# A change to a kernel

A Trainium2 kernel in raw Bass. Each change is traced through the code before it is run; then its result is given, and at the end why.

## The inputs

From the reference program:

~~~python
kernel_name = 'mk_metaformer_d4_conv_nchw256_r4_406051'
~~~

The reference program's inputs, by name, type and shape:

~~~text
x: float32 [8, 64, 16, 16]
L0_conv_Wq: float32 [64, 64]
L0_conv_bq: float32 [64]
L0_conv_Wk: float32 [64, 64]
L0_conv_bk: float32 [64]
L0_conv_Wv: float32 [128, 64]
L0_conv_bv: float32 [128]
L0_conv_Wf: float32 [64, 64]
L0_conv_bf: float32 [64]
L0_conv_bn_gamma: float32 [64]
L0_conv_bn_beta: float32 [64]
L0_conv_bn_mean: float32 [64]
L0_conv_bn_var: float32 [64]
L0_ffn_router_w: float32 [8, 64]
L0_ffn_w1: float32 [8, 64, 64]
L0_ffn_b1: float32 [8, 64]
L0_ffn_w2: float32 [8, 64, 64]
L0_ffn_b2: float32 [8, 64]
L1_conv_qkv_w: float32 [192, 64]
L1_conv_qkv_b: float32 [192]
L1_conv_fc_w: float32 [4, 4]
L1_conv_fc_b: float32 [4]
L1_conv_ln_g: float32 [16]
L1_conv_ln_b: float32 [16]
L1_conv_proj_w: float32 [64, 64]
L1_conv_proj_b: float32 [64]
L1_ffn_gate_w: float32 [64, 16]
L1_ffn_gate_b: float32 [16]
L1_ffn_w1: float32 [16, 64, 128]
L1_ffn_w2: float32 [16, 64, 128]
L1_ffn_w3: float32 [16, 128, 64]
L2_conv_phi_w: float32 [24, 256]
L2_conv_phi_b: float32 [24]
L2_conv_rms_w: float32 [256]
L2_conv_alpha_pre: float32 [1]
L2_conv_alpha_post: float32 [1]
L2_conv_alpha_res: float32 [1]
L2_conv_conv_w: float32 [64, 64, 3, 3]
L2_conv_conv_b: float32 [64]
L2_ffn_router_w: float32 [8, 64]
L2_ffn_w1: float32 [8, 64, 64]
L2_ffn_b1: float32 [8, 64]
L2_ffn_w2: float32 [8, 64, 64]
L2_ffn_b2: float32 [8, 64]
L3_conv_codebook: float32 [256, 64]
L3_ffn_gate_w: float32 [64, 8]
L3_ffn_gate_b: float32 [8]
L3_ffn_W1: float32 [8, 64, 128]
L3_ffn_b1: float32 [8, 128]
L3_ffn_W2: float32 [8, 128, 64]
L3_ffn_b2: float32 [8, 64]
~~~

## The kernel

This version passes the check below. Parts that the changes do not touch are left out, as marked.

~~~python
import concourse.bass as bass
from concourse import mybir
from contextlib import ExitStack
B, C, H, W = 8, 64, 16, 16
P = 128
NT = B * H * W // P
HALF = NT // 2
NPIX = H * W
DILS = (1, 2, 4, 8)
PADX = 8
CODES = 256
EPS_C, EPS_T = 1e-6, 1e-5
MOE = [dict(E=8, D2=64, act="gelu", skip=True, norm=True, swiglu=False),
       dict(E=16, D2=128, act="silu", skip=False, norm=True, swiglu=True),
       dict(E=8, D2=64, act="gelu", skip=True, norm=True, swiglu=False),
       dict(E=8, D2=128, act="gelu", skip=False, norm=False, swiglu=False)]
PACKS = {
    "c0": [("wqkv", P, 256), ("xT", P, NT * C), ("bqkv", P, 256), ("ident", P, P), ("headmask", P, 128),
           ("headmean", P, P), ("blockmask", P, 16)],
    "c1": [("xR", P, NT * C), ("wf", P, 64), ("bf", P, 64), ("bng", P, 64), ("bnb", P, 64),
           ("bnm", P, 64), ("bnv", P, 64)],
    "r": [("rw0", P, 8), ("rw1", P, 16), ("rw2", P, 8), ("rw3", P, 8), ("gb1", P, 16), ("gb3", P, 8),
# ... lines 23 to 33 left out
STAGED = ("m0", "m1", "m2", "m3")
WSCALE = 64.0
CSCALE = 16.0
SPLIT = [("c0", "wqkv"), ("r", "rw0"), ("m0", "w1_0"), ("m0", "w2_0"), ("l1", "qkvw"), ("r", "rw1"), ("m1", "w1_1"),
         ("m1", "wu_1"), ("m1", "w2_1"), ("l2", "convw"), ("r", "rw2"), ("m2", "w1_2"), ("m2", "w2_2"), ("l2", "cbT"),
         ("r", "rw3"), ("m3", "w1_3"), ("m3", "w2_3")]
HALF_PACK = [("identh", P, P), ("rowshift", P, 3 * P), ("sel0", 16, 4 * P), ("sel1", 32, 16 * P), ("sel3", 16, 8 * P)]
def pack_columns(spec):
    at, where = 0, {}
    for name, rows, cols in spec:
        where[name] = (at, rows, cols)
        at += cols
    return where, at
def metaformer(nc: bass.Bass, dram, codebook, out):
    fp32, fp16, i32, u32 = mybir.dt.float32, mybir.dt.float16, mybir.dt.int32, mybir.dt.uint32
    ALU = mybir.AluOpType
    ACT = mybir.ActivationFunctionType
    AX = mybir.AxisListType.X
    ctx = ExitStack()
    with ctx:
        def sb(name, shape, dt=fp32):
            return ctx.enter_context(nc.sbuf_tensor(name, shape, dt))
        def sem(name):
            return ctx.enter_context(nc.semaphore(name))
        packs, K = {}, {}
        kvx_mem = sb("kvx_mem", [P, 3 * (NT + 2 * PADX) * 2 * C])
# ... lines 60 to 73 left out
        WH, WL = {}, {}
# ... lines 75 to 78 left out
        res = sb("res", [P, NT, C])
# ... lines 80 to 90 left out
        big = sb("big", [P, 2 * 2304])
# ... lines 92 to 107 left out
        q1 = sb("q1", [P, NT, C])
        kvx = kvx_mem[:, :].rearrange("p (r x a c) -> p r x a c", r=3, a=2, c=C)
# ... lines 110 to 117 left out
        fx = sb("fx", [P, NT, C])
# ... lines 119 to 139 left out
        rp = sb("rp", [P, NT, 16])
        rk = sb("rk", [P, NT, 16])
        o1 = sb("o1", [P, NT, 16])
        o2 = sb("o2", [P, NT, 16])
        rm = [sb(f"rm{i}", [P, NT]) for i in range(6)]
        c2 = sb("c2", [P, NT, 32], fp16)
        cT = sb("cT", [32, NT * P], fp16)
        b2s = sb("b2s", [16, 2, 64], fp16)
        b2f = sb("b2f", [16, 64])
        DEPTH, LAG = 4, 3
        g = sb("g", [P, DEPTH, 512])
        u = big[:, 0:DEPTH * 512].rearrange("p (a c) -> p a c", a=DEPTH)
        gw = big[:, DEPTH * 512:2 * DEPTH * 512].rearrange("p (a c) -> p a c", a=DEPTH)
        gh, gl = (a[:, :, :].rearrange("p t c -> p (t c)").bitcast(fp16).rearrange("p (a c) -> p a c", a=DEPTH)
                  for a in (q1, fx))
        bank = [ctx.enter_context(nc.psum_tensor(f"bank{i}", [P, 512], fp32)) for i in range(8)]
        loaded = {pk: sem("loaded_" + pk) for pk in packs}
        S = {n: sem(n) for n in (
            "vec_step src_ready high_ready low_ready halves_T chan_act chan_vec wsplit_high wsplit "
            "consts_set qkv_out qkv_in sq_ready qk_normed q_T q_chan kv_out kv_sq "
            "kvn_out heads_ready gate_out gmax_ready gexp_ready gated wf_in wf_out "
            "logits_out sub_ready exp_ready comb_ready comb_T comb_act comb_vec b2_ready "
            "h_out act_out branch_in cb_out weighted unit_high unit_low_vec unit_low_pool second_out acc_in "
            "pool_step guess_ready rstd_ready kv1_out kv1_in shift_out shift_in att_sub att_exp stk_ready mix_set mix_out pb_out pbias_in "
# ... lines 164 to 167 left out
        chunks = 4
        SPL = ["ln0", "ln1", "ln2", "stk", "fln", "ln3", "ln4", "ln5", "ln6", "ln7"]
        TRN = [x for x in SPL if x != "ln4"]
        units = [m["E"] * m["D2"] // P for m in MOE]
        first_unit = [chunks * sum(units[:m]) for m in range(4)]
        def tiles(h, i, k):
            return slice(2 * i + h, 2 * (i + k) + h - 1, 2)
        def low_on_pool(m, k):
            return MOE[m]["swiglu"] or k % 2 == 1
        def lows(m, k, pool):
            before = sum(low_on_pool(a, b) == pool for a in range(m) for b in range(chunks * units[a]))
            return before + sum(low_on_pool(m, b) == pool for b in range(k + 1))
        AFTER_MOE = ("ln2", "ln4", "ln6")
        def chunk_before(m, k, steps):
            c, left = divmod(k - LAG - steps, units[m])
            return c - 1 if left == 0 and 1 <= c < chunks and m < 3 else None
        @block.sync
        def _(sp):
            for pk in ("c0", "r", "m1", "l2", "m3"):
                sp.dma_start(packs[pk], dram[pk]).then_inc(loaded[pk], 16)
            for c in range(chunks):
                sp.wait_ge(S["acc_in"], 3 * chunks + c + 1)
                t = slice(4 * c, 4 * c + 4)
                sp.dma_start(out[:, t, :], res[:, t, :]).then_inc(S["stored"], 16)
            sp.wait_ge(S["stored"], 16 * chunks)
        @block.gpsimd
        def _(pool):
            nc.gpsimd.memset(ones[:, :], 1.0).then_inc(S["consts_set"], 1)
            nc.gpsimd.memset(zrow[:, :], 0.0).then_inc(S["consts_set"], 1)
            for n, (pk, name) in enumerate(SPLIT):
                pool.wait_ge(loaded[pk], 16)
                nc.gpsimd.tensor_scalar(K[name], K[name], WSCALE, 1.0, ALU.mult, ALU.mult)\
                    .then_inc(S["wsplit_high"], 1)
                pool.wait_ge(S["wsplit_high"], 2 * n + 1)
                nc.gpsimd.tensor_copy(WH[name], K[name]).then_inc(S["wsplit_high"], 1)
                pool.wait_ge(S["wsplit_high"], 2 * n + 2)
                nc.gpsimd.tensor_tensor(WL[name], K[name], WH[name], ALU.subtract).then_inc(S["wsplit"], 1)
            pool.wait_ge(S["wsplit"], len(SPLIT))
            pool.wait_ge(S["kv_out"], 1)
            pool.wait_ge(S["halves_T"], 4)
            nc.gpsimd.memset(kvx_mem[:, :], 0.0).then_inc(S["pads_set"], 1)
            steps = [0]
            def pseq(ins):
                steps[0] += 1
                ins.then_inc(S["pool_step"], 1)
                pool.wait_ge(S["pool_step"], steps[0])
            def newton(m, c):
                t = slice(4 * c, 4 * c + 4)
                y, x, w = rstd[:, t], veps[:, t], newt[:, t]
                pool.wait_ge(S["guess_ready"], 3 * m + c + 1)
                for i in range(3):
                    pseq(nc.gpsimd.tensor_tensor(w, y, y, ALU.mult))
                    pseq(nc.gpsimd.tensor_tensor(w, w, x, ALU.mult))
                    pseq(nc.gpsimd.tensor_scalar(w, w, -0.5, 1.5, ALU.mult, ALU.add))
                    last = nc.gpsimd.tensor_tensor(y, y, w, ALU.mult)
                    if i < 2:
                        pseq(last)
                last.then_inc(S["rstd_ready"], 1)
            def unit_lows(m):
                for k in range(chunks * units[m] + LAG + 1):
                    c = chunk_before(m, k, 1)
                    if c is not None:
                        newton(m, c)
                    if k < chunks * units[m] and low_on_pool(m, k):
                        n = first_unit[m] + k
                        pool.wait_ge(S["unit_high"], n + 1)
                        nc.gpsimd.tensor_tensor(gl[:, n % DEPTH, :], gw[:, n % DEPTH, :], gh[:, n % DEPTH, :],
                                                ALU.subtract).then_inc(S["unit_low_pool"], 1)
            for m in range(3):
                unit_lows(m)
            for x in range(NT):
                pool.wait_ge(S["idx_ready"], x + 1)
                nc.gpsimd.indirect_dma_start(
                    out=zq[:, x, :], out_offset=None, in_=codebook,
                    in_offset=bass.IndirectOffsetOnAxis(ap=ix8[:, x, 0:1], axis=0)).then_inc(S["gathered"], 16)
            unit_lows(3)
        @block.scalar
        def _(act):
            for pk in ("c1", "half", "m0", "l1", "m2"):
                act.dma_start(packs[pk], dram[pk]).then_inc(loaded[pk], 16)
            def high(name, c, src=xn):
                act.wait_ge(S["src_ready"], chunks * SPL.index(name) + c + 1)
                nc.scalar.activation(xt[:, 4 * c:4 * c + 4, 0, :], src[:, 4 * c:4 * c + 4, :], ACT.Copy)\
                    .then_inc(S["high_ready"], 1)
            def split(name):
                src = {"stk": stk, "fln": fx}.get(name, xn)
                for c in range(3 if name in AFTER_MOE else 0, chunks):
                    high(name, c, src)
                if name in TRN:
                    act.wait_ge(S["halves_T"], 2 * TRN.index(name) + 1)
                    nc.scalar.activation(xs[:, 0:1024], bank[6][:, :].bitcast(fp16), ACT.Copy)\
                        .then_inc(S["chan_act"], 1)
            def moe(m):
                cfg = MOE[m]
                E = cfg["E"]
                act.wait_ge(S["sub_ready"], m + 1)
                nc.scalar.activation(rp[:, :, 0:E], rl[:, :, 0:E], ACT.Exp).then_inc(S["exp_ready"], 1)
                act.wait_ge(S["comb_T"], 2 * m + 1)
                nc.scalar.activation(cT[0:2 * E, 0:1024], bank[4][0:2 * E, :].bitcast(fp16), ACT.Copy)\
                    .then_inc(S["comb_act"], 1)
                N = chunks * units[m]
                for k in range(N + LAG + 1):
                    n = first_unit[m] + k
                    c = chunk_before(m, k, 3)
                    if c is not None:
                        high(f"ln{2 * m + 2}", c)
                    if k < N:
                        act.wait_ge(S["h_out"], n + 1)
                        if n >= DEPTH:
                            act.wait_ge(S["second_out"], n - DEPTH + 1)
                        if cfg["swiglu"]:
                            nc.scalar.activation(g[:, n % DEPTH, :], bank[k % 2][:, :], ACT.Silu, scale=1 / WSCALE)\
                                .then_inc(S["act_out"], 1)
                        else:
                            nc.scalar.activation(g[:, n % DEPTH, :], bank[k % 4][:, :], ACT.Gelu,
                                                 bias=K[f"b1_{m}"][:, k % units[m]:k % units[m] + 1],
                                                 scale=1 / WSCALE).then_inc(S["act_out"], 1)
                    if 1 <= k <= N:
                        act.wait_ge(S["weighted"], n)
                        nc.scalar.activation(gh[:, (n - 1) % DEPTH, :], gw[:, (n - 1) % DEPTH, :], ACT.Copy)\
                            .then_inc(S["unit_high"], 1)
            split("ln0")
            act.wait_ge(S["qkv_in"], 8)
            nc.scalar.activation(big[:, 0:2048].rearrange("p (t c) -> p t c", c=P), qkv[:, :, 0:P], ACT.Square)\
                .then_inc(S["sq_ready"], 1)
            for j in range(2):
                act.wait_ge(S["q_T"], j + 1)
                nc.scalar.activation(qC[:, 4 * j:4 * j + 4, :], bank[6 + j][:, :], ACT.Copy)\
                    .then_inc(S["q_chan"], 1)
            act.wait_ge(S["gmax_ready"], 1)
            for j in range(4):
                nc.scalar.activation(eg[:, j, :], bank[2 + j // 2][:, 256 * (j % 2):256 * (j % 2) + 256], ACT.Exp,
                                     bias=small[:, 4 + j:5 + j], scale=1.0 / 128,
                                     accum_out=small[:, 8 + j:9 + j]).then_inc(S["gexp_ready"], 1)
            split("ln1")
            act.wait_ge(loaded["r"], 16)
            moe(0)
            split("ln2")
            act.wait_ge(S["pads_set"], 1)
            for n in range(8):
                i, r = n // 2, 2 * (n % 2)
                act.wait_ge(S["shift_out"], n + 1)
                for kv in range(2):
                    nc.scalar.activation(kvx[:, r, PADX:PADX + NT, kv, 16 * i:16 * i + 16],
                                         bank[n][:, :].rearrange("p (x a c) -> p x a c", a=2, c=16)[:, :, kv, :],
                                         ACT.Copy).then_inc(S["shift_in"], 1)
            act.wait_ge(S["att_sub"], 1)
            nc.scalar.activation(le[:, :, :, :, :], lg[:, :, :, :, :], ACT.Exp, scale=8 ** -0.5)\
                .then_inc(S["att_exp"], 1)
            split("stk")
            act.wait_ge(S["cent_ready"], 1)
            nc.scalar.activation(fq[:, :, :], fx[:, :, :], ACT.Square).then_inc(S["fsq_ready"], 1)
            split("fln")
            split("ln3")
            moe(1)
            split("ln4")
            for x in range(NT):
                if x == 8:
                    act.wait_ge(S["cz_ready"], 1)
                    nc.scalar.activation(hx[:, 8:24], co[:, 8:24], ACT.Exp).then_inc(S["ce_ready"], 1)
                    nc.scalar.activation(hx[:, 0:8], co[:, 0:8], ACT.Exp, scale=-1.0).then_inc(S["ce_ready"], 1)
                act.wait_ge(S["stack_T"], x + 1)
                nc.scalar.activation(stack[:, :, x, :], bank[2 + x % 4][:, 0:3 * P].rearrange("p (r t) -> p r t", r=3),
                                     ACT.Copy).then_inc(S["stack_act"], 1)
            split("ln5")
            moe(2)
            split("ln6")
            act.wait_ge(S["zz_ready"], 1)
            for x in range(NT):
                if x >= 2:
                    act.wait_ge(S["dot_in"], x - 1)
                nc.scalar.activation(zc[:, x % 2, :], cc, ACT.Identity, bias=zz[:, x:x + 1])\
                    .then_inc(S["zc_ready"], 1)
# ... lines 341 to 343 left out
        def _(dve):
            V = nc.vector
            steps = [0]
            def seq(ins):
                steps[0] += 1
                ins.then_inc(S["vec_step"], 1)
                dve.wait_ge(S["vec_step"], steps[0])
            def bc(ap, n):
                return ap.unsqueeze(len(ap.shape)).broadcast_to(list(ap.shape) + [n])
            def row(ap, n):
                return ap.unsqueeze(1).broadcast_to([ap.shape[0], n] + list(ap.shape[1:]))
            def guess(dst, src, n):
                bits = seed[:, 0:n]
                seq(V.tensor_scalar(bits, src.bitcast(i32), 1, None, ALU.arith_shift_right))
                return V.tensor_scalar(dst.bitcast(i32), bits, -1.0, float(0x5F3759DF), ALU.mult, ALU.add)
            def rsqrt(dst, src, n):
                seq(guess(dst, src, n))
                bits = seed[:, 0:n]
                tmp = bits.bitcast(fp32)
                for _ in range(3):
                    seq(V.scalar_tensor_tensor(tmp, dst, -0.5, dst, ALU.mult, ALU.mult))
                    seq(V.tensor_tensor(tmp, tmp, src, ALU.mult))
                    seq(V.scalar_tensor_tensor(dst, tmp, 1.5, dst, ALU.add, ALU.mult))
            def low(name, c, src=xn):
                t = slice(4 * c, 4 * c + 4)
                dve.wait_ge(S["high_ready"], chunks * SPL.index(name) + c + 1)
                V.tensor_tensor(xt[:, t, 1, :], src[:, t, :], xt[:, t, 0, :], ALU.subtract)\
                    .then_inc(S["low_ready"], 1)
            def split(name):
                src = {"stk": stk, "fln": fx}.get(name, xn)
                for c in range(3 if name in AFTER_MOE else 0, chunks):
                    low(name, c, src)
                if name in TRN:
                    dve.wait_ge(S["halves_T"], 2 * TRN.index(name) + 2)
                    V.tensor_copy(xs[:, 1024:2048], bank[7][:, :].bitcast(fp16)).then_inc(S["chan_vec"], 1)
            def stats(src, x0, x1, eps):
                for x in range(x0, x1):
                    last = V.bn_stats(bst[:, x, :], src[:, x, :])
                seq(last)
                for x in range(x0, x1):
                    last = V.bn_aggr(mv[:, x, :], bst[:, x, :])
                seq(last)
                seq(V.tensor_scalar_add(veps[:, x0:x1], mv[:, x0:x1, 1], eps))
            def normed(src, x0, x1):
                seq(V.tensor_tensor(xn[:, x0:x1, :], src[:, x0:x1, :], bc(mv[:, x0:x1, 0], C), ALU.subtract))
                for x in range(x0, x1, 4):
                    V.tensor_tensor(xn[:, x:x + 4, :], xn[:, x:x + 4, :], bc(rstd[:, x:x + 4], C), ALU.mult)\
                        .then_inc(S["src_ready"], 1)
            def ln(s, src, eps):
                x0 = 12 if f"ln{s}" in AFTER_MOE else 0
                stats(src, x0, NT, eps)
                rsqrt(rstd[:, x0:NT], veps[:, x0:NT], NT - x0)
                normed(src, x0, NT)
                dve.wait_ge(S["src_ready"], chunks * SPL.index(f"ln{s}") + chunks)
                split(f"ln{s}")
            def routing(m):
                cfg = MOE[m]
                E = cfg["E"]
# ... lines 402 to 410 left out
                seq(V.tensor_reduce(mxl, L, AX, ALU.max))
                V.tensor_tensor(L, L, bc(mxl, E), ALU.subtract).then_inc(S["sub_ready"], 1)
                if cfg["skip"]:
                    V.tensor_tensor(base[:, :, :], res[:, :, :], xn[:, :, :], ALU.add)
# ... lines 415 to 438 left out
                seq(V.tensor_scalar_mul(hi, Pb, CSCALE))
                V.scalar_tensor_tensor(lo, Pb, CSCALE, hi, ALU.mult, ALU.subtract).then_inc(S["comb_ready"], 1)
                if f"b2_{m}" in K:
                    seq(V.tensor_scalar_mul(b2s[:, 0, :], K[f"b2_{m}"], WSCALE))
                    V.scalar_tensor_tensor(b2s[:, 1, :], K[f"b2_{m}"], WSCALE, b2s[:, 0, :], ALU.mult, ALU.subtract)\
                        .then_inc(S["b2_ready"], 1)
                dve.wait_ge(S["comb_T"], 2 * m + 2)
                V.tensor_copy(cT[0:2 * E, 1024:2048], bank[5][0:2 * E, :].bitcast(fp16)).then_inc(S["comb_vec"], 1)
            def moe(m):
                cfg = MOE[m]
                routing(m)
                U = units[m]
                N = chunks * U
                for k in range(N + LAG + 1):
                    n = first_unit[m] + k
                    if k < N:
                        dve.wait_ge(S["act_out"], n + 1)
                        src = g[:, n % DEPTH, :]
                        if cfg["swiglu"]:
                            V.tensor_tensor(u[:, n % DEPTH, :], src, bank[2 + k % 2][:, :], ALU.mult)\
                                .then_inc(S["branch_in"], 1)
                            dve.wait_ge(S["branch_in"], k + 1)
                            src = u[:, n % DEPTH, :]
                        dve.wait_ge(S["cb_out"], n + 1)
                        V.tensor_tensor(gw[:, n % DEPTH, :], src, bank[4 + k % 2][:, :], ALU.mult)\
                            .then_inc(S["weighted"], 1)
                    if 1 <= k <= N and not low_on_pool(m, k - 1):
                        dve.wait_ge(S["unit_high"], n)
                        V.tensor_tensor(gl[:, (n - 1) % DEPTH, :], gw[:, (n - 1) % DEPTH, :],
                                        gh[:, (n - 1) % DEPTH, :], ALU.subtract).then_inc(S["unit_low_vec"], 1)
                    c = chunk_before(m, k, 2)
                    if c is not None:
                        dve.wait_ge(S["rstd_ready"], 3 * m + c + 1)
                        normed(res, 4 * c, 4 * c + 4)
                    c = chunk_before(m, k, 4)
                    if c is not None:
                        low(f"ln{2 * m + 2}", c)
                    if k > LAG and (k - LAG) % U == 0:
                        c = (k - LAG) // U - 1
                        dve.wait_ge(S["second_out"], first_unit[m] + U * (c + 1))
                        src = base if cfg["skip"] else res
                        t = slice(4 * c, 4 * c + 4)
                        acc = bank[6 + c % 2][:, :].rearrange("p (t a c) -> p t a c", a=2, c=C)
                        seq(V.scalar_tensor_tensor(res[:, t, :], acc[:, :, 0, :], 1 / (WSCALE * CSCALE), src[:, t, :],
                                                   ALU.mult, ALU.add))
                        V.scalar_tensor_tensor(res[:, t, :], acc[:, :, 1, :], 1 / (WSCALE * CSCALE), res[:, t, :],
                                               ALU.mult, ALU.add).then_inc(S["acc_in"], 1)
                        if c < 3 and m < 3:
                            dve.wait_ge(S["acc_in"], m * chunks + c + 1)
                            stats(res, 4 * c, 4 * c + 4, EPS_C)
                            guess(rstd[:, t], veps[:, t], 4).then_inc(S["guess_ready"], 1)
                dve.wait_ge(S["acc_in"], (m + 1) * chunks)
            dve.wait_ge(loaded["c0"], 16)
            ln(0, K["xT"].rearrange("p (t c) -> p t c", c=C), EPS_C)
            dve.wait_ge(loaded["c1"], 16)
# ... lines 494 to 511 left out
            for a, dst in ((0, q1[:, :, :]), (1, qk[:, :, 1, :])):
                V.tensor_tensor(dst, qk[:, :, a, :], bc(rq[:, :, a], 64), ALU.mult)\
                    .then_inc(S["qk_normed"], 1)
            dve.wait_ge(S["kv_out"], 1)
            seq(V.tensor_tensor(kvm[:, :, :], bank[4][:, :].rearrange("p (j c) -> p j c", c=P),
                                row(K["headmask"], 4), ALU.mult))
# ... lines 518 to 546 left out
                    last = V.scalar_tensor_tensor(res[q, 8 * j:8 * j + 8, :],
                                                  bank[2 * h + j][q, :].rearrange("p (t c) -> p t c", c=C), 0.0,
                                                  xR[q, 8 * j:8 * j + 8, :], ALU.max, ALU.add)
            seq(last)
            dve.wait_ge(loaded["r"], 16)
            ln(1, res, EPS_T)
            moe(0)
            ln(2, res, EPS_C)
            dve.wait_ge(loaded["l1"], 16)
            dve.wait_ge(S["pads_set"], 1)
            seq(V.tensor_tensor(mix[:, :].rearrange("p (t c) -> p t c", c=16),
                                K["fcmask"].rearrange("p (t c) -> p t c", c=16), bc(K["fcrep"], 16), ALU.mult))
            for h in range(2):
                q = slice(64 * h, 64 * h + 64)
                V.tensor_tensor(mix[q, :], mix[q, :], K["ident"][q, 64 * h:64 * h + 64], ALU.add)
            seq(V.tensor_scalar_mul(projs[:, :], K["projw"], K["lng"]))
            for name, a in (("mix", mix[:, :]), ("projs", projs[:, :])):
                seq(V.tensor_scalar_mul(WH[name], a, WSCALE))
                V.scalar_tensor_tensor(WL[name], a, WSCALE, WH[name], ALU.mult, ALU.subtract)\
# ... lines 566 to 569 left out
                src = bank[n % 4][:, 0:384].rearrange("p (t c) -> p t c", c=192)
                V.scalar_tensor_tensor(q1[:, t, :], src[:, :, 0:64], 1 / WSCALE, row(K["qkvb"][:, 0:64], 2),
                                       ALU.mult, ALU.add)
                V.scalar_tensor_tensor(kvx[:, 1, PADX + 2 * n:PADX + 2 * n + 2, :, :].rearrange("p t a c -> p t (a c)"),
                                       src[:, :, 64:192], 1 / WSCALE, row(K["qkvb"][:, 64:192], 2), ALU.mult, ALU.add)\
                    .then_inc(S["kv1_in"], 1)
            dve.wait_ge(S["kv1_in"], 8)
            dve.wait_ge(S["pb_out"], 1)
            V.tensor_tensor(pbias[:, :], bank[4][:, 0:64], K["projb"], ALU.add).then_inc(S["pbias_in"], 1)
            for r in (1, 0, 2):
                for i, d in enumerate(DILS):
                    if r != 1:
                        dve.wait_ge(S["shift_in"], 2 * (2 * i + r // 2) + 2)
                    pr = big[:, 2304 * (i % 2):2304 * (i % 2) + 768].rearrange("p (x s c) -> p x s c", s=3, c=16)
                    for s in range(3):
                        x0 = PADX + (s - 1) * d
                        last = V.tensor_tensor(pr[:, :, s, :], q1[:, :, 16 * i:16 * i + 16],
                                               kvx[:, r, x0:x0 + NT, 0, 16 * i:16 * i + 16], ALU.mult)
                    seq(last)
# ... lines 589 to 593 left out
            seq(V.tensor_reduce(lm[:, :], lg3, AX, ALU.max))
            V.tensor_tensor(lg3, lg3, bc(lm[:, :], 9), ALU.subtract).then_inc(S["att_sub"], 1)
            dve.wait_ge(S["att_exp"], 1)
            seq(V.tensor_reduce(ls[:, :], le3, AX, ALU.add))
# ... lines 598 to 610 left out
            for c in range(chunks):
                q = slice(32 * c, 32 * c + 32)
                V.tensor_tensor(s3[:, q, :], s3[:, q, :], bc(ls[:, q], 8), ALU.mult).then_inc(S["src_ready"], 1)
            dve.wait_ge(S["src_ready"], chunks * SPL.index("stk") + chunks)
            split("stk")
            V.tensor_tensor(base[:, :, :], res[:, :, :], row(pbias[:, :], NT), ALU.add).then_inc(S["stk_ready"], 1)
            dve.wait_ge(S["mix_out"], 1)
            for h in range(2):
# ... lines 619 to 624 left out
            seq(V.tensor_scalar_mul(small[:, :], small[:, :], 1.0 / 16))
            V.tensor_tensor(f3, f3, bc(small[:, :], 16), ALU.subtract).then_inc(S["cent_ready"], 1)
            dve.wait_ge(S["fsq_ready"], 1)
            seq(V.tensor_reduce(veps[:, :], fq[:, :, :].rearrange("p x (t c) -> p (x t) c", c=16), AX, ALU.add))
            seq(V.tensor_scalar(veps[:, :], veps[:, :], 1.0 / 16, 1e-5, ALU.mult, ALU.add))
            rsqrt(rstd[:, :], veps[:, :], 64)
            for c in range(chunks):
                q = slice(16 * c, 16 * c + 16)
                V.tensor_tensor(f3[:, q, :], f3[:, q, :], bc(rstd[:, q], 16), ALU.mult).then_inc(S["src_ready"], 1)
            dve.wait_ge(S["src_ready"], chunks * SPL.index("fln") + chunks)
            split("fln")
            dve.wait_ge(S["proj_out"], 1)
# ... lines 637 to 662 left out
            M = hx[:, 8:24].rearrange("p (a b) -> p a b", b=4)
            MT = hx[:, 8:24].rearrange("p (a b) -> p b a", b=4)
# ... lines 665 to 684 left out
            ln(6, res, EPS_C)
            dve.wait_ge(S["wsplit"], len(SPLIT))
            V.tensor_tensor(cb2, K["cbT"], K["cbT"], ALU.mult).then_inc(S["cb_sq"], 1)
            seq(V.tensor_tensor(fq[:, :, :], xn[:, :, :], xn[:, :, :], ALU.mult))
            V.tensor_reduce(zz[:, :], fq[:, :, :], AX, ALU.add)
            dve.wait_ge(S["dot_out"], 1)
            V.tensor_scalar_mul(cc, bank[5][:, 0:CODES], WSCALE ** -2).then_inc(S["zz_ready"], 1)
            for x in range(NT):
                n, e = x // 2, x % 2
# ... lines 694 to 696 left out
                V.scalar_tensor_tensor(nd[:, e, :], bank[n % 4][:, 256 * e:256 * e + 256], 2.0 / WSCALE,
                                       zc[:, e, :], ALU.mult, ALU.subtract).then_inc(S["dot_in"], 1)
                dve.wait_ge(S["dot_in"], x + 1)
                seq(V.max(mx8[:, x, :], nd[:, e, :]))
# ... lines 701 to 709 left out
        def _(pe):
            T = nc.tensor
            ident = K["ident"]
            def transposed(name):
                for j in range(2):
                    if name in AFTER_MOE:
                        pe.wait_ge(S["acc_in"], chunks * AFTER_MOE.index(name) + 3 + j)
                    for x in range(8):
                        if x % 4 == 0:
                            pe.wait_ge(S["low_ready"], chunks * SPL.index(name) + 2 * j + x // 4 + 1)
                        mm = T.transpose(bank[6 + j][:, :].bitcast(fp16)[:, P * x:P * x + P],
                                         xt[:, 8 * j + x, :, :].rearrange("p a c -> p (a c)"), K["identh"])
                    mm.then_inc(S["halves_T"], 1)
            def chan_ready(name):
                pe.wait_ge(S["chan_act"], TRN.index(name) + 1)
                pe.wait_ge(S["chan_vec"], TRN.index(name) + 1)
            def project(dst, x, name):
                T.matmul(dst, xs[:, P * x:P * x + P], WH[name], start=True, stop=False)
                return T.matmul(dst, xs[:, P * x:P * x + P], WL[name], start=False, stop=True)
            def split_weights(name):
                pe.wait_ge(S["wsplit"], [b for _, b in SPLIT].index(name) + 1)
            def moe(m):
                cfg = MOE[m]
                E, U = cfg["E"], units[m]
                sel = K["sel1" if m == 1 else "sel3" if m == 3 else "sel0"]
                N = chunks * U
                n0 = first_unit[m]
                def first(k):
                    n, c, un = n0 + k, k // U, k % U
                    hb = 2 if cfg["swiglu"] else 4
                    if k >= hb:
                        pe.wait_ge(S["act_out"], n - hb + 1)
                    if cfg["swiglu"] and k >= 2:
                        pe.wait_ge(S["branch_in"], k - 1)
                    x = xs[:, 512 * c:512 * c + 512]
                    names = [(f"w1_{m}", bank[k % hb])] + ([("wu_1", bank[2 + k % 2])] if cfg["swiglu"] else [])
                    for name, dst in names:
                        T.matmul(dst[:, :], WH[name][:, P * un:P * un + P], x, start=True, stop=False)
                        mm = T.matmul(dst[:, :], WL[name][:, P * un:P * un + P], x, start=False, stop=True)
                    mm.then_inc(S["h_out"], 1)
                def spread(k):
                    n, c, un = n0 + k, k // U, k % U
                    if k >= 2:
                        pe.wait_ge(S["weighted"], n - 1)
                    T.matmul(bank[4 + k % 2][:, :], sel[:, P * un:P * un + P], cT[0:2 * E, 512 * c:512 * c + 512],
                             start=True, stop=True).then_inc(S["cb_out"], 1)
                def second(k):
                    n, c, un = n0 + k, k // U, k % U
                    out_bank = bank[6 + c % 2]
                    if un == 0:
                        if m * chunks + c >= 2:
                            pe.wait_ge(S["acc_in"], m * chunks + c - 1)
                        if not cfg["swiglu"]:
                            for t in range(4):
                                T.matmul(out_bank[:, P * t:P * t + P], cT[0:2 * E, 512 * c + P * t:512 * c + P * t + P],
                                         b2s[:, :, :].rearrange("p a c -> p (a c)"), start=(t == 0), stop=False,
                                         skip_group_check=True)
                    pe.wait_ge(S["unit_high"], n + 1)
                    for part, a in ((gh, 0), (gl, 1)):
                        if a == 1:
                            on_pool = low_on_pool(m, k)
                            pe.wait_ge(S["unit_low_pool" if on_pool else "unit_low_vec"], lows(m, k, on_pool))
                        for t in range(4):
                            for b, w in ((0, WH), (1, WL)):
                                mm = T.matmul(out_bank[:, P * t + 64 * b:P * t + 64 * b + 64],
                                              part[:, n % DEPTH, P * t:P * t + P],
                                              w[f"w2_{m}"][:, 64 * un:64 * un + 64],
                                              start=(cfg["swiglu"] and un == 0 and t == 0 and a == 0 and b == 0),
                                              stop=(un == U - 1 and a == 1), skip_group_check=True)
                    mm.then_inc(S["second_out"], 1)
                chan_ready(f"ln{2 * m + 1}")
                split_weights(f"w2_{m}")
                for x in range(NT):
                    mm = project(bank[5][:, E * x:E * x + E], x, f"rw{m}")
                mm.then_inc(S["logits_out"], 1)
                first(0)
                first(1)
                pe.wait_ge(S["comb_ready"], m + 1)
                for j in range(2):
                    for x in range(8):
                        mm = T.transpose(bank[4 + j][0:2 * E, :].bitcast(fp16)[:, P * x:P * x + P],
                                         c2[:, 8 * j + x, 0:2 * E], K["identh"])
                    mm.then_inc(S["comb_T"], 1)
                pe.wait_ge(S["comb_act"], m + 1)
                pe.wait_ge(S["comb_vec"], m + 1)
                if not cfg["swiglu"]:
                    pe.wait_ge(S["b2_ready"], [1, 0, 2, 3][m])
                for k in range(N + LAG):
                    if 2 <= k < N:
                        first(k)
                    if k < N:
                        spread(k)
                    if k >= LAG:
                        second(k - LAG)
            pe.wait_ge(loaded["half"], 16)
            transposed("ln0")
            chan_ready("ln0")
            split_weights("wqkv")
            for n in range(8):
                if n >= 4:
                    pe.wait_ge(S["qkv_in"], n - 3)
                for e in range(2):
                    mm = project(bank[n % 4][:, 256 * e:256 * e + 256], 2 * n + e, "wqkv")
                mm.then_inc(S["qkv_out"], 1)
            pe.wait_ge(S["qk_normed"], 1)
            for i in range(HALF):
                mm = T.transpose(bank[6 + i // 4][:, P * (i % 4):P * (i % 4) + P],
                                 q1[:, 2 * i:2 * i + 2, :], ident)
                if i % 4 == 3:
                    mm.then_inc(S["q_T"], 1)
            pe.wait_ge(S["qk_normed"], 2)
            for h in range(2):
                for j in range(4):
                    for e in range(2):
                        tt = 2 * (2 * j + e) + h
                        mm = T.matmul(bank[4][64 * h:64 * h + 64, P * j:P * j + P], qkv[:, tt, 64:128],
                                      qkv[:, tt, 128:256], start=(j == 0 and e == 0), stop=(j == 3 and e == 1),
                                      skip_group_check=True)
            mm.then_inc(S["kv_out"], 1)
            pe.wait_ge(S["kv_sq"], 1)
            T.matmul(bank[5][:, 0:64], K["headmean"], kvs[:, :], start=True, stop=True).then_inc(S["kvn_out"], 1)
            pe.wait_ge(S["heads_ready"], 1)
            pe.wait_ge(S["q_chan"], 2)
            for bd, b0 in ((bdg, 2), (bdc, 0)):
                for j in range(4):
                    mm = T.matmul(bank[b0 + j // 2][:, 256 * (j % 2):256 * (j % 2) + 256], bd[:, j, :, :].rearrange("p a c -> p (a c)"),
                                  qC[:, 2 * j:2 * j + 2, :], start=True, stop=True)
            mm.then_inc(S["gate_out"], 1)
            pe.wait_ge(S["gated"], 4)
            pe.wait_ge(S["wf_in"], 1)
            pe.wait_ge(S["consts_set"], 1)
            for h in range(2):
                q = slice(64 * h, 64 * h + 64)
                for j in range(2):
# ... lines 844 to 846 left out
                    for x in range(8):
                        mm = T.matmul(bank[2 * h + j][q, 64 * x:64 * x + 64],
                                      qkg[q, :, :].rearrange("p j (y x) -> p (j y) x", x=W)[:, :, 8 * j + x],
                                      wfs[q, :], start=False, stop=True, skip_group_check=True)
            mm.then_inc(S["wf_out"], 1)
            transposed("ln1")
            moe(0)
# ... lines 854 to 859 left out
            for n in range(8):
                if n >= 4:
                    pe.wait_ge(S["kv1_in"], n - 3)
                for e in range(2):
                    mm = project(bank[n % 4][:, 192 * e:192 * e + 192], 2 * n + e, "qkvw")
                mm.then_inc(S["kv1_out"], 1)
            pe.wait_ge(S["kv1_in"], 8)
            pe.wait_ge(S["pbias_in"], 1)
            for n in range(8):
                i = n // 2
                mm = T.matmul(bank[n][:, :], K["shift"][:, P * n:P * n + P],
                              kvx[:, 1, PADX:PADX + NT, :, 16 * i:16 * i + 16], start=True, stop=True)
                mm.then_inc(S["shift_out"], 1)
            for name, weight, done in (("stk", "mix", "mix_out"), ("fln", "projs", "proj_out")):
                transposed(name)
                chan_ready(name)
                for x in range(NT):
                    mm = project(bank[x // 8][:, 64 * (x % 8):64 * (x % 8) + 64], x, weight)
                mm.then_inc(S[done], 1)
            transposed("ln3")
            moe(1)
            pe.wait_ge(S["low_ready"], chunks * SPL.index("ln4") + chunks)
            for x in range(NT):
                if x >= 4:
                    pe.wait_ge(S["stack_act"], x - 3)
                T.matmul(bank[2 + x % 4][:, 0:3 * P], xt[:, x, :, :].rearrange("p a c -> p (a c)"), K["rowshift"],
                         start=True, stop=True).then_inc(S["stack_T"], 1)
                if x == 3:
                    pe.wait_ge(S["xsum_ready"], 1)
# ... lines 889 to 899 left out
            for x in range(NT):
# ... lines 901 to 910 left out
                if x in (8, NT - 1):
                    mm.then_inc(S["conv_out"], 1)
            transposed("ln5")
            moe(2)
# ... lines 915 to 927 left out
def kernel(**inputs):
# ... lines 929 to 944 left out
    for name, src in (("bf", "bf"), ("bng", "bn_gamma"), ("bnb", "bn_beta"), ("bnm", "bn_mean"), ("bnv", "bn_var")):
# ... lines 946 to 971 left out
    parts["lng"] = np.tile(v["L1_conv_ln_g"], 8)[:, None]
    parts["lnb"] = np.broadcast_to(np.tile(v["L1_conv_ln_b"], 8)[:, None], (P, P))
# ... lines 974 to 988 left out
    for name, E, per, size in (("sel0", 8, 2, 1.0), ("sel1", 16, 1, 1 / WSCALE), ("sel3", 8, 1, 1.0)):
        expert = np.arange(E // per * P) // (P // per)
        parts[name] = (np.tile(np.arange(E), 2)[:, None] == expert[None, :]) * size
    def pack(spec, dtype):
        where, width = pack_columns(spec)
        a = np.zeros((P, width), dtype)
        for name, (at, rows, cols) in where.items():
            a[0:rows, at:at + cols] = parts[name].astype(dtype) if dtype != np.float32 else parts[name]
        return a
# ... lines 998 to 1003 left out
    for name, a in arrays.items():
        dram[name[3:]] = nc.dram_tensor(name, a.shape, mybir.dt.from_np(a.dtype), kind="ExternalInput").ap()
    codebook = dram.pop("codebook")
    out = nc.dram_tensor("out_tokens", (P, NT, C), mybir.dt.float32, kind="ExternalOutput").ap()
# ... lines 1008 to 1012 left out
~~~

## The check

Each version is built for the chip and then run in the instruction-level simulator with its race detector on. The run must end, and the outputs must be finite and agree with the reference within bounds. A version can fail by a data race, a semaphore race, a deadlock, NaN or inf, wrong values, a read of memory that it has not written, or a refusal by the build. The simulator fills memory that was never written with NaN and refuses most reads of bytes that still belong to an earlier tile. The race detector takes semaphore waits and drains, with what follows from them, as order. Queue order serves between TensorE's matmuls and transposes, except in the row-tile case below; on another engine it does not order a compute instruction's write after an earlier compute instruction's read, whatever the distance. It also counts as data races, when nothing orders them, two engines on one PSUM bank and 32-partition quadrant, reads included; two matmuls from different row tiles of one tiling mode into one bank and quadrant; and two Pool instructions in which different Q7 cores both read or both write the same 16 partitions, the cores being counted from each operand's start partition. A wait on an engine's compute instruction covers its earlier compute instructions. Most reads of SBUF or PSUM bytes last written under another tensor's name are refused, padding included.

## Change 1, to the kernel above

~~~diff
--- before.py
+++ after.py
@@ -146,12 +146,14 @@
         cT = sb("cT", [32, NT * P], fp16)
         b2s = sb("b2s", [16, 2, 64], fp16)
         b2f = sb("b2f", [16, 64])
-        DEPTH, LAG = 4, 3
-        g = sb("g", [P, DEPTH, 512])
-        u = big[:, 0:DEPTH * 512].rearrange("p (a c) -> p a c", a=DEPTH)
-        gw = big[:, DEPTH * 512:2 * DEPTH * 512].rearrange("p (a c) -> p a c", a=DEPTH)
-        gh, gl = (a[:, :, :].rearrange("p t c -> p (t c)").bitcast(fp16).rearrange("p (a c) -> p a c", a=DEPTH)
-                  for a in (q1, fx))
+        DEPTH = 8
+        HIGH_LAG, LOW_LAG, LAG = 2, 3, 5
+        ring = DEPTH * 512
+        g = kvx_mem[:, 0:ring].rearrange("p (a c) -> p a c", a=DEPTH)
+        gw = kvx_mem[:, ring:2 * ring].rearrange("p (a c) -> p a c", a=DEPTH)
+        gh = kvx_mem[:, 2 * ring:5 * ring // 2].bitcast(fp16).rearrange("p (a c) -> p a c", a=DEPTH)
+        gl = kvx_mem[:, 5 * ring // 2:3 * ring].bitcast(fp16).rearrange("p (a c) -> p a c", a=DEPTH)
+        u = big[:, 0:ring].rearrange("p (a c) -> p a c", a=DEPTH)
         bank = [ctx.enter_context(nc.psum_tensor(f"bank{i}", [P, 512], fp32)) for i in range(8)]
         loaded = {pk: sem("loaded_" + pk) for pk in packs}
         S = {n: sem(n) for n in (
@@ -202,10 +204,6 @@
                 nc.gpsimd.tensor_copy(WH[name], K[name]).then_inc(S["wsplit_high"], 1)
                 pool.wait_ge(S["wsplit_high"], 2 * n + 2)
                 nc.gpsimd.tensor_tensor(WL[name], K[name], WH[name], ALU.subtract).then_inc(S["wsplit"], 1)
-            pool.wait_ge(S["wsplit"], len(SPLIT))
-            pool.wait_ge(S["kv_out"], 1)
-            pool.wait_ge(S["halves_T"], 4)
-            nc.gpsimd.memset(kvx_mem[:, :], 0.0).then_inc(S["pads_set"], 1)
             steps = [0]
             def pseq(ins):
                 steps[0] += 1
@@ -233,8 +231,13 @@
                         pool.wait_ge(S["unit_high"], n + 1)
                         nc.gpsimd.tensor_tensor(gl[:, n % DEPTH, :], gw[:, n % DEPTH, :], gh[:, n % DEPTH, :],
                                                 ALU.subtract).then_inc(S["unit_low_pool"], 1)
-            for m in range(3):
-                unit_lows(m)
+            unit_lows(0)
+            pool.wait_ge(S["second_out"], chunks * units[0])
+            for x in (0, PADX + NT):
+                nc.gpsimd.memset(kvx[:, :, x:x + PADX, :, :].rearrange("p r x a c -> p r (x a c)"), 0.0)\
+                    .then_inc(S["pads_set"], 1)
+            unit_lows(1)
+            unit_lows(2)
             for x in range(NT):
                 pool.wait_ge(S["idx_ready"], x + 1)
                 nc.gpsimd.indirect_dma_start(
@@ -282,9 +285,10 @@
                             nc.scalar.activation(g[:, n % DEPTH, :], bank[k % 4][:, :], ACT.Gelu,
                                                  bias=K[f"b1_{m}"][:, k % units[m]:k % units[m] + 1],
                                                  scale=1 / WSCALE).then_inc(S["act_out"], 1)
-                    if 1 <= k <= N:
-                        act.wait_ge(S["weighted"], n)
-                        nc.scalar.activation(gh[:, (n - 1) % DEPTH, :], gw[:, (n - 1) % DEPTH, :], ACT.Copy)\
+                    if HIGH_LAG <= k < N + HIGH_LAG:
+                        n -= HIGH_LAG
+                        act.wait_ge(S["weighted"], n + 1)
+                        nc.scalar.activation(gh[:, n % DEPTH, :], gw[:, n % DEPTH, :], ACT.Copy)\
                             .then_inc(S["unit_high"], 1)
             split("ln0")
             act.wait_ge(S["qkv_in"], 8)
@@ -303,7 +307,6 @@
             act.wait_ge(loaded["r"], 16)
             moe(0)
             split("ln2")
-            act.wait_ge(S["pads_set"], 1)
             for n in range(8):
                 i, r = n // 2, 2 * (n % 2)
                 act.wait_ge(S["shift_out"], n + 1)
@@ -462,11 +465,12 @@
                         dve.wait_ge(S["cb_out"], n + 1)
                         V.tensor_tensor(gw[:, n % DEPTH, :], src, bank[4 + k % 2][:, :], ALU.mult)\
                             .then_inc(S["weighted"], 1)
-                    if 1 <= k <= N and not low_on_pool(m, k - 1):
-                        dve.wait_ge(S["unit_high"], n)
-                        V.tensor_tensor(gl[:, (n - 1) % DEPTH, :], gw[:, (n - 1) % DEPTH, :],
-                                        gh[:, (n - 1) % DEPTH, :], ALU.subtract).then_inc(S["unit_low_vec"], 1)
-                    c = chunk_before(m, k, 2)
+                    if LOW_LAG <= k < N + LOW_LAG and not low_on_pool(m, k - LOW_LAG):
+                        n -= LOW_LAG
+                        dve.wait_ge(S["unit_high"], n + 1)
+                        V.tensor_tensor(gl[:, n % DEPTH, :], gw[:, n % DEPTH, :], gh[:, n % DEPTH, :],
+                                        ALU.subtract).then_inc(S["unit_low_vec"], 1)
+                    c = chunk_before(m, k, 3)
                     if c is not None:
                         dve.wait_ge(S["rstd_ready"], 3 * m + c + 1)
                         normed(res, 4 * c, 4 * c + 4)
@@ -478,10 +482,8 @@
                         dve.wait_ge(S["second_out"], first_unit[m] + U * (c + 1))
                         src = base if cfg["skip"] else res
                         t = slice(4 * c, 4 * c + 4)
-                        acc = bank[6 + c % 2][:, :].rearrange("p (t a c) -> p t a c", a=2, c=C)
-                        seq(V.scalar_tensor_tensor(res[:, t, :], acc[:, :, 0, :], 1 / (WSCALE * CSCALE), src[:, t, :],
-                                                   ALU.mult, ALU.add))
-                        V.scalar_tensor_tensor(res[:, t, :], acc[:, :, 1, :], 1 / (WSCALE * CSCALE), res[:, t, :],
+                        acc = bank[6 + c % 2][:, 0:256].rearrange("p (t c) -> p t c", c=C)
+                        V.scalar_tensor_tensor(res[:, t, :], acc, 1 / (WSCALE * CSCALE), src[:, t, :],
                                                ALU.mult, ALU.add).then_inc(S["acc_in"], 1)
                         if c < 3 and m < 3:
                             dve.wait_ge(S["acc_in"], m * chunks + c + 1)
@@ -553,7 +555,6 @@
             moe(0)
             ln(2, res, EPS_C)
             dve.wait_ge(loaded["l1"], 16)
-            dve.wait_ge(S["pads_set"], 1)
             seq(V.tensor_tensor(mix[:, :].rearrange("p (t c) -> p t c", c=16),
                                 K["fcmask"].rearrange("p (t c) -> p t c", c=16), bc(K["fcrep"], 16), ALU.mult))
             for h in range(2):
@@ -576,6 +577,7 @@
             dve.wait_ge(S["kv1_in"], 8)
             dve.wait_ge(S["pb_out"], 1)
             V.tensor_tensor(pbias[:, :], bank[4][:, 0:64], K["projb"], ALU.add).then_inc(S["pbias_in"], 1)
+            dve.wait_ge(S["pads_set"], 2)
             for r in (1, 0, 2):
                 for i, d in enumerate(DILS):
                     if r != 1:
@@ -734,6 +736,7 @@
                 sel = K["sel1" if m == 1 else "sel3" if m == 3 else "sel0"]
                 N = chunks * U
                 n0 = first_unit[m]
+                ahead = 0 if cfg["swiglu"] else 1
                 def first(k):
                     n, c, un = n0 + k, k // U, k % U
                     hb = 2 if cfg["swiglu"] else 4
@@ -761,9 +764,10 @@
                             pe.wait_ge(S["acc_in"], m * chunks + c - 1)
                         if not cfg["swiglu"]:
                             for t in range(4):
-                                T.matmul(out_bank[:, P * t:P * t + P], cT[0:2 * E, 512 * c + P * t:512 * c + P * t + P],
-                                         b2s[:, :, :].rearrange("p a c -> p (a c)"), start=(t == 0), stop=False,
-                                         skip_group_check=True)
+                                for b in range(2):
+                                    T.matmul(out_bank[:, 64 * t:64 * t + 64],
+                                             cT[0:2 * E, 512 * c + P * t:512 * c + P * t + P], b2s[:, b, :],
+                                             start=(t == 0 and b == 0), stop=False, skip_group_check=True)
                     pe.wait_ge(S["unit_high"], n + 1)
                     for part, a in ((gh, 0), (gl, 1)):
                         if a == 1:
@@ -771,7 +775,7 @@
                             pe.wait_ge(S["unit_low_pool" if on_pool else "unit_low_vec"], lows(m, k, on_pool))
                         for t in range(4):
                             for b, w in ((0, WH), (1, WL)):
-                                mm = T.matmul(out_bank[:, P * t + 64 * b:P * t + 64 * b + 64],
+                                mm = T.matmul(out_bank[:, 64 * t:64 * t + 64],
                                               part[:, n % DEPTH, P * t:P * t + P],
                                               w[f"w2_{m}"][:, 64 * un:64 * un + 64],
                                               start=(cfg["swiglu"] and un == 0 and t == 0 and a == 0 and b == 0),
@@ -795,8 +799,8 @@
                 if not cfg["swiglu"]:
                     pe.wait_ge(S["b2_ready"], [1, 0, 2, 3][m])
                 for k in range(N + LAG):
-                    if 2 <= k < N:
-                        first(k)
+                    if 2 <= k + ahead < N:
+                        first(k + ahead)
                     if k < N:
                         spread(k)
                     if k >= LAG:
~~~

### Trace

1. Hunks in order.
- Tensors: `g` becomes a view of `kvx_mem` instead of a tensor of its own; `gw` moves there from `big`, and `gh`, `gl` from `q1`, `fx`; `u` stays in `big`. DEPTH goes 4 to 8, LAG 3 to 5, with new HIGH_LAG 2 and LOW_LAG 3.
- Pool prologue: the whole `kvx_mem` memset and its three waits go.
- Pool body: two pad memsets after `unit_lows(0)`, so `pads_set` reaches 2.
- ScalarE loop: `gh` is made two units late. The `pads_set` wait before shift evacuation is removed.
- VectorE loop: `gl` is made three units late; `normed` moves from `chunk_before(m, k, 2)` to `chunk_before(m, k, 3)`.
- VectorE accumulation: one read of 256 columns of banks 6/7.
- VectorE `pads_set` wait moves to just before the shift products, value 2.
- PE: `ahead`; bias and second matmuls fold high and low weights into the same 64 columns; `first(k + ahead)`.

2. Space and shapes. `kvx_mem` has 3 * 32 * 2 * 64 = 12288 fp32 columns. `ring` = 4096, so `g` takes 0:4096, `gw` 4096:8192, `gh` 8192:10240 (4096 fp16) and `gl` 10240:12288. The end is exactly the tensor's end. `u` takes 4096 of the 4608 columns in `big`. All views keep one tensor name. Fits.

3. Does folding the accumulators break the PSUM flags? For m=0, the start flag is on t=0, b=0 only. That matmul has 128 output partitions, and by the Trainium skill's PSUM page it clears the written bits of the whole bank over the quadrants it writes. Later columns find clear bits and overwrite; b=1 adds. For m=1 the start is on un=0, t=0, a=0, b=0, and b=1 then adds. The sum of both halves is what the old code added in two steps. The single VectorE instruction takes one PSUM input and one SBUF input, which is legal. Columns 256:512 are no longer read. Consistent.

4. Ring reuse at DEPTH 8. Unit n writes slot n % 8 after `act.wait_ge(S["second_out"], n - DEPTH + 1)`, i.e. `second` of unit n-8 is done, which followed its `unit_high` and `unit_low_*` waits. At n=8 the value is 1. PE at loop k issues `second(k - 5)`, so unit 0 is consumed at PE k=5, after `spread(5)`. No cycle of depth arises: `spread(5)` needs `weighted` 4, and `unit_high` 1 comes at ScalarE k=2. For m=0 the low of unit 0 comes on VectorE at k=3, since `low_on_pool(0, 0)` is false. That is before PE needs it. Closed by the margin 8 > 5.

5. `first(k + ahead)`, ahead = 1 for m=0. `first(0)`, `first(1)` precede the loop; k=1 issues `first(2)`, and k=14 issues `first(15)`; none is skipped. At k=3, `first(4)` wants `act_out` 1, already produced. For m=1, ahead = 0 is the old order. The sequence is whole.

6. Is the interleaving of the overlapped layernorm still feasible? Three of the places that share the chunk timetable:
- VectorE: `c = chunk_before(m, k, 3)` then `normed(res, 4 * c, 4 * c + 4)`, which increments `src_ready`.
- ScalarE, a line outside the diff: `c = chunk_before(m, k, 3)` then `high(f"ln{2 * m + 2}", c)`, which waits on `src_ready`.
- VectorE: `chunk_before(m, k, 4)` for `low`.
Before the change `normed` stood at step 2, one trip before `high`. Now both stand at the same k. Which comes first within that trip?

7. Run m=0: units = 8 * 64 / 128 = 4, N = 16, LAG = 5. `chunk_before(0, k, 3)` is divmod(k - 8, 4). At k=8 it gives c=0, left=0, and 1 <= 0 fails. At k=12 it gives (1, 0), so it returns chunk 0. So k=12 < N=16 is the trip in question.

8. ScalarE at k=12. `high("ln2", 0)` comes first in the body and waits `src_ready` >= 4 * 2 + 0 + 1 = 9. Only after it does the same trip reach `nc.scalar.activation(g[...` with `.then_inc(S["act_out"], 1)` for n=12. Trips 0 to 11 have raised `act_out` to 12.

9. VectorE at k=12. The body opens with `dve.wait_ge(S["act_out"], n + 1)`, that is 13. The `normed(res, 0, 4)` which would raise `src_ready` from 8 to 9 stands lower in the same trip. `src_ready` is at 8: four from ln0 and four from ln1.

10. Could another source raise either count? From 8 on, `src_ready` is otherwise incremented for chunks 1 and 2 in later trips of `moe(0)`, in `ln(2, ...)`, after `moe(0)`, and in later stages. All are behind this point in VectorE's stream. `act_out` is raised only in ScalarE's `moe`, one per unit, in order. So ScalarE waits for 9, VectorE must pass `act_out` >= 13 first, and ScalarE issues that only after its wait. A cycle of two, on every schedule. With the old step 2 and LAG 3, `normed` of chunk 0 sat at k=9 and `high` at k=10, so VectorE needed only `act_out` 10, which trip 9 had supplied.

11. The other engines do not release it. Pool's `newton(0, 0)` sits at `chunk_before(m, k, 1)`, k=10, and needs `guess_ready` from VectorE k=9 (k - LAG = 4). It completes, and does not touch `src_ready`. PE stops in `spread(14)`, which waits for `weighted` 13.

12. Pad memsets: `kvx[:, :, x:x + PADX, :, :]` with x=0 and 24 covers both pads, after `second_out` 16, when the rings of m=0 are consumed. VectorE waits `pads_set` 2 before reading shifted rows. No stall beyond what is found.

13. Removed wait `pool.wait_ge(S["wsplit"], len(SPLIT))`. It suggests that staged weights might live in `kvx_mem`. `g` in m=0 is ordered only after `wsplit` 4 through `split_weights("w2_0")`, so m1 to m3 staging there could race with it. Where `packs` of STAGED lie is in lines 60 to 73, left out; this stays a possibility and not a finding.

14. Weighing. The cycle at m=0, k=12 is certain from printed lines: `src_ready` 9 against `act_out` 13, each behind the other. The staging overlap rests on unseen lines and ranks below. The forecast is that the run stops in the first MoE with ScalarE and VectorE waiting on each other.

Verdict before the run: it deadlocks (chance of passing: 3 in 100).

### Result

The version failed with a data race.

~~~text
RaceCondition: Single-core race (core 0)
WRITE(kvx_mem) without proper synchronization with prior op READ(kvx_mem) which is Pool instruction #31, but this WRITE is only synchronized with Pool instructions through #19.
Prior Instruction I-117 :  PL TensorTensor wait:S[wsplit_high]>=16 out=[dt.float16@wu_1_low_set:[[2048, 128], [1, 2048]]] in=[dt.float32@kvx_mem_set+6912:[[12288, 128], [1, 2048]], dt.float16@wu_1_high_set:[[2048, 128], [1, 2048]]] op=AluOpType.subtract  update:S[wsplit]++1
Current Instruction I-697 : ACT Activation wait:S[weighted]>=1 out=[dt.float16@kvx_mem_set+16384:[[24576, 128], [1, 512]]] in=[dt.float32@kvx_mem_set+4096:[[12288, 128], [1, 512]], 0, 1, 0] func=ActivationFunctionType.Copy  update:S[unit_high]++1
~~~

## Trying a fix

Step 13 raised it: Pool #31 reads staged `wu_1` at columns 6912 to 8959; ScalarE I-697 writes `gh` from 8192, ordered only through Pool #19. ScalarE must await all splits before its first `g` write. Steps 6 to 11 give the second fault, `high`'s trip; moving it keeps `normed` late.

~~~diff
--- before.py
+++ after.py
@@ -272,5 +272,5 @@
                 for k in range(N + LAG + 1):
                     n = first_unit[m] + k
-                    c = chunk_before(m, k, 3)
+                    c = chunk_before(m, k, 4)
                     if c is not None:
                         high(f"ln{2 * m + 2}", c)
@@ -306,4 +306,5 @@
             split("ln1")
             act.wait_ge(loaded["r"], 16)
+            act.wait_ge(S["wsplit"], len(SPLIT))
             moe(0)
             split("ln2")
~~~

`wsplit` 17 orders ScalarE after every staged read; `act_out` and `unit_high` carry that order to VectorE and Pool. Pool's splits wait only on loads and themselves, so no cycle arises. With `high` at step 4, chunk 0 runs at k=13 after `normed` at 12, and chunk 2 at k=21, the last trip; `low` follows there. The remaining risk is another user of `kvx_mem` or `big` in left-out lines. Chance of passing: 80 in 100.

The patched version passed the check.

The run confirms both edits together; neither hunk was tested alone, so no run shows the stall of steps 6 to 11, and the patched version was not run on a chip. The patch cures the race. It gives up the overlap of `moe(0)`'s activations with the later splits. That all of `m0` to `m3` is staged in `kvx_mem` rests on left-out lines. No other printed place needs mending.

## Why change 1 failed

The rule is the check's: a write must be ordered after another engine's earlier read by semaphore waits or drains and what follows from them. Before the change `g`, `gw`, `gh` and `gl` lay outside `kvx_mem`, and `pool.wait_ge(S["wsplit"], len(SPLIT))` stood before its memset, with `pads_set` for later users.

For the second fault: a wait never ends when the increment that it needs stands behind another engine's wait for an increment that the waiting engine issues only later. `normed` one trip ahead of `high` had prevented that.

A chip can be harmed: per the Trainium skill's architecture page, engines synchronise only through semaphores, so an early write could corrupt `wu_1`.

The trace in hindsight. Step 13 had the place and the right count, `wsplit` 4 against the later splits, but set it aside as "a possibility and not a finding". The printed code does not give the columns, yet the removed lines tell enough: Pool waited for its own `wsplit` at `len(SPLIT)` before `nc.gpsimd.memset(kvx_mem[:, :], 0.0)`. Such a wait has a purpose if the splits still read `kvx_mem`. Asking what replaced it for the new first writers on ScalarE and VectorE would have shown that only `wsplit` 4 did, which leaves out the later splits.

Step 14's forecast that the run stops with ScalarE and VectorE waiting on each other, and the verdict of a deadlock, were false for this run: it failed with the race. Step 14 also ranked by certainty alone. The racing copy belongs to unit 0, at ScalarE k=2, long before the k=12 stop.

That stop recounts correctly, but no run shows it, since the race came first. The patched version lacks it: `chunk_before(m, k, 4)` puts ScalarE's `high` at k=13, after trip 12 has raised `act_out` to 13.

To carry over. When a change moves buffers into memory whose old first write stood behind a completion wait, and deletes that wait, find for each new first writer which semaphore value or drain now orders it after every earlier reader and writer of its bytes.
